# A change to a kernel

A Trainium2 kernel in Tile for eight cores. Each change is traced through the code before it is run; then its result is given, and at the end why.

## The inputs

From the reference program:

~~~python
kernel_name = 'mk_sandwich_d1_jaxref_r4_e464f4'
def setup_float32(seed: int=0):
    np.random.seed(seed)
    _w = jnp.asarray
    def _L0_attn_setup():
        import jax, jax.numpy as jnp
        import numpy as np
        EPS = 1e-06
        N_HEADS = 16
        def _stable_softmax(x):
            x_max = jax.lax.stop_gradient(jnp.max(x, axis=-1, keepdims=True))
            exp_x = jnp.exp(jnp.clip(x - x_max, -50.0, 50.0))
            return exp_x / (jnp.sum(exp_x, axis=-1, keepdims=True) + EPS)
        key = jax.random.key(0)
        k1, k2, k3 = jax.random.split(key, 3)
        B, S, D = (2, 512, 256)
        x = jax.random.normal(k1, (B, S, D), dtype=jnp.float32)
        Wqkv = jax.random.normal(k2, (3 * D, D), dtype=jnp.float32) * 0.02
        Wout = jax.random.normal(k3, (D, D), dtype=jnp.float32) * (0.02 / np.sqrt(2))
        return {'x': x, 'Wqkv': Wqkv, 'Wout': Wout}
    _L0_attn_in = _L0_attn_setup()
    def _L0_ffn_setup():
        import jax, jax.numpy as jnp
        import numpy as np
        D_IN, D_HID = (256, 1024)
        def _ternary(key, shape):
            return jax.random.randint(key, shape, -1, 2).astype(jnp.float32)
        def _tlin(x, w, s):
            return jnp.einsum('bsi,oi->bso', x, w) * s
        key = jax.random.key(0)
        ks = jax.random.split(key, 12)
        inv = lambda fan: 1.0 / np.sqrt(fan).astype(np.float32)
        return {'x': jax.random.normal(ks[0], (4, 512, D_IN), dtype=jnp.float32), 'w1_w': _ternary(ks[1], (D_HID, D_IN)), 'w1_s': jax.random.uniform(ks[2], (D_HID,), dtype=jnp.float32) * inv(D_IN), 'w2_w': _ternary(ks[3], (D_HID, D_IN)), 'w2_s': jax.random.uniform(ks[4], (D_HID,), dtype=jnp.float32) * inv(D_IN), 'h1_w': _ternary(ks[5], (D_HID, D_HID)), 'h1_s': jax.random.uniform(ks[6], (D_HID,), dtype=jnp.float32) * inv(D_HID), 'h2_w': _ternary(ks[7], (D_HID, D_HID)), 'h2_s': jax.random.uniform(ks[8], (D_HID,), dtype=jnp.float32) * inv(D_HID), 'w3_w': _ternary(ks[9], (D_IN, D_HID)), 'w3_s': jax.random.uniform(ks[10], (D_IN,), dtype=jnp.float32) * inv(D_HID)}
    _L0_ffn_in = _L0_ffn_setup()
    _d = {'L0_attn_x': _L0_attn_in['x'], 'L0_attn_Wqkv': _L0_attn_in['Wqkv'], 'L0_attn_Wout': _L0_attn_in['Wout'], 'L0_ffn_w1_w': _L0_ffn_in['w1_w'], 'L0_ffn_w1_s': _L0_ffn_in['w1_s'], 'L0_ffn_w2_w': _L0_ffn_in['w2_w'], 'L0_ffn_w2_s': _L0_ffn_in['w2_s'], 'L0_ffn_h1_w': _L0_ffn_in['h1_w'], 'L0_ffn_h1_s': _L0_ffn_in['h1_s'], 'L0_ffn_h2_w': _L0_ffn_in['h2_w'], 'L0_ffn_h2_s': _L0_ffn_in['h2_s'], 'L0_ffn_w3_w': _L0_ffn_in['w3_w'], 'L0_ffn_w3_s': _L0_ffn_in['w3_s']}
    _x0 = _d['L0_attn_x']
    _d['L0_attn_x'] = jax.random.normal(jax.random.fold_in(jax.random.key(0), 1), (4, 1024, 256), dtype=_x0.dtype)
    del _x0
    return _d
def setup_inputs():
    return {k: jnp.asarray(v).astype(jnp.bfloat16) for k, v in setup_float32(0).items()}
~~~

## The kernel

This version passes the check below.

~~~python
import contextlib
import concourse.bass as bass
import concourse.tile as tile
from concourse import mybir
BF = mybir.dt.bfloat16
F32 = mybir.dt.float32
ALU = mybir.AluOpType
ACT = mybir.ActivationFunctionType
PSUM = bass.MemoryType.PSUM
ET = mybir.EngineType
def input_shard_spec():
    return {"L0_attn_x": (("core_a", "core_b"), None, None)}
def kernel(tc, ins, outs):
    with contextlib.ExitStack() as es:
        Kernel(tc, ins, outs[0], es).run()
SB = (3, 2)
MC = 4
class Kernel:
    def __init__(self, tc, ins, out, es):
        self.tc, self.nc, self.ins, self.out = tc, tc.nc, ins, out
        pool = lambda **k: es.enter_context(tc.tile_pool(**k))
        self.cp = pool(name="const", bufs=1)
        self.wk = pool(name="work", bufs=2)
        self.pp = pool(name="pt", bufs=3)
        self.ps_s = pool(name="ps_s", bufs=1, space=PSUM)
        self.ps_av = pool(name="ps_av", bufs=1, space=PSUM)
        self.ps_m = pool(name="ps_m", bufs=2, space=PSUM)
    def run(self):
        engines = {ET.PE, ET.Activation, ET.DVE, ET.Pool}
        with self.tc.manual_schedule(engines=engines):
            self.loads()
            self.consts()
            self.main()
            self.gather()
    def loads(self):
        nc, cp, ins = self.nc, self.cp, self.ins
        x = ins["L0_attn_x"][0, :, :]
        self.xs = xs = cp.tile([128, 8, 256], BF, name="xs")
        xv = x.rearrange("(h i p) d -> p i h d", h=2, p=128)
        for i0, n in ((0, 1), (1, 3)):
            for i in range(i0, i0 + n):
                nc.scalar.dma_start(out=xs[:, 2 * i:2 * i + 2, :], in_=xv[:, i, :, :])
        def wT(name, rows, cols):
            t = cp.tile([128, cols // 128, rows], BF, name=name + "T")
            nc.sync.dma_start_transpose(out=t[:], in_=ins[name][:, :])
            return t
        self.wqkvT = wT("L0_attn_Wqkv", 768, 256)
        self.sb = {}
        for n, w in (("w1", 1024), ("w2", 1024), ("h1", 1024), ("h2", 1024), ("w3", 256)):
            t = cp.tile([128, w], BF, name="sb_" + n)
            nc.sync.dma_start(out=t[:], in_=ins[f"L0_ffn_{n}_s"][:].unsqueeze(0).to_broadcast([128, w]))
            self.sb[n] = t
        self.woT = wT("L0_attn_Wout", 256, 256)
        self.raw = {}
        for n, r, c in (("w1", 1024, 256), ("w2", 1024, 256), ("h1", 1024, 1024), ("h2", 1024, 1024), ("w3", 256, 1024)):
            self.raw[n] = wT(f"L0_ffn_{n}_w", r, c)
        self.xo = cp.tile([128, 4, 256], BF, name="xo")
        off = nc.sync.snap(nc.sync.partition_id() % 2 * 512)
        nc.sync.dma_start(out=self.xo[:], in_=x[bass.ds(off, 512), :].rearrange("(t p) d -> p t d", p=128))
        self.half = nc.tensor.snap(nc.tensor.partition_id() % 2)
    def consts(self):
        nc, cp = self.nc, self.cp
        warm = cp.tile([128, 1], F32, name="warm")
        self.ones = cp.tile([128, 512], BF, name="ones")
        nc.vector.memset(self.ones[:], 1.0)
        self.mhalf = cp.tile([128, 1], F32, name="mhalf")
        nc.gpsimd.memset(self.mhalf[:], -0.5)
        nc.scalar.activation(out=warm[:], in_=self.mhalf[:], func=ACT.Exp)
        self.ident = ident = cp.tile([128, 128], BF, name="ident")
        nc.gpsimd.memset(ident[:], 1.0)
        nc.gpsimd.affine_select(out=ident[:], in_=ident[:], compare_op=ALU.is_equal, fill=0.0, base=0, pattern=[[-1, 128]], channel_multiplier=1)
        msk = cp.tile([128, 4, 2], F32, name="msk")
        nc.gpsimd.memset(msk[:], 1.0)
        nc.gpsimd.affine_select(out=msk[:], in_=msk[:], compare_op=ALU.is_ge, fill=0.0, base=0, pattern=[[-32, 4], [-16, 2]], channel_multiplier=1)
        nc.gpsimd.affine_select(out=msk[:], in_=msk[:], compare_op=ALU.is_ge, fill=0.0, base=15, pattern=[[32, 4], [16, 2]], channel_multiplier=-1)
        self.m2 = m2 = cp.tile([128, 2], F32, name="m2")
        nc.gpsimd.tensor_tensor(out=msk[:, 0:2, :], in0=msk[:, 0:2, :], in1=msk[:, 2:4, :], op=ALU.add)
        nc.gpsimd.tensor_tensor(out=m2[:], in0=msk[:, 0, :], in1=msk[:, 1, :], op=ALU.add)
        self.KT = cp.tile([128, 2, 1024], BF, name="KT")
        self.Qm = cp.tile([128, 2, 4, 2, 128], BF, name="Qm")
        self.V = cp.tile([128, 8, 16, 17], BF, name="V")
        nc.gpsimd.memset(self.V[:, :, :, 16:17], 1.0)
        self.xT = cp.tile([128, 2, 1024], BF, name="xT")
    def rstd(self, var, tag):
        r = self.wk.tile([128, 1], F32, name="r" + tag)
        self.nc.vector.tensor_scalar(out=var, in0=var, scalar1=1e-5, scalar2=None, op0=ALU.add)
        self.nc.gpsimd.tensor_tensor(out=r[:], in0=var, in1=self.mhalf[:], op=ALU.pow)
        return r[:]
    def stats(self, src, tag):
        nc, wk = self.nc, self.wk
        st = wk.tile([128, 6], F32, name="st" + tag)
        mv = wk.tile([128, 2], F32, name="mv" + tag)
        nc.vector.bn_stats(out=st[:], in_=src)
        nc.vector.bn_aggr(out=mv[:], in_=st[:])
        return mv[:, 0:1], self.rstd(mv[:, 1:2], tag)
    def p_stats(self, p):
        nc, wk = self.nc, self.wk
        mv = wk.tile([128, 2, 2], F32, name="mv1")
        sts = [wk.tile([128, 6], F32, name=f"st1{h}") for h in range(2)]
        for h in range(2):
            nc.vector.bn_stats(out=sts[h][:], in_=self.xs[:, 2 * p + h, :])
        for h in range(2):
            nc.vector.bn_aggr(out=mv[:, h, :], in_=sts[h][:])
        r = wk.tile([128, 2], F32, name="r1")
        nc.vector.tensor_scalar(out=mv[:, :, 1], in0=mv[:, :, 1], scalar1=1e-5, scalar2=None, op0=ALU.add)
        nc.gpsimd.tensor_tensor(out=r[:], in0=mv[:, :, 1], in1=self.mhalf[:].to_broadcast([128, 2]), op=ALU.pow)
        self.st1[p] = mv, r
    def p_norm(self, p):
        nc = self.nc
        mv, r = self.st1.pop(p)
        xn = self.wk.tile([128, 2, 256], BF, name="xn")
        pT = self.ps_m.tile([128, 2, 2, 128], BF, name="pm")
        for h in range(2):
            nc.vector.tensor_scalar(out=xn[:, h, :], in0=self.xs[:, 2 * p + h, :], scalar1=mv[:, h, 0:1], scalar2=r[:, h:h + 1], op0=ALU.subtract, op1=ALU.mult)
            for d in range(2):
                nc.tensor.transpose(out=pT[:, h, d, :], in_=xn[:, h, d * 128:(d + 1) * 128], identity=self.ident[:])
        self.pT[p] = pT
    def xT_of(self, p, d):
        return self.xT[:, d, :].rearrange("p (h t) -> p h t", h=2)[:, :, p * 128:(p + 1) * 128]
    def p_xT(self, p):
        self.nc.vector.tensor_copy(out=self.xT[:].rearrange("p d (h t) -> p h d t", h=2)[:, :, :, p * 128:(p + 1) * 128], in_=self.pT.pop(p)[:])
    def p_k(self, p):
        nc, W = self.nc, self.wqkvT
        pk = self.ps_m.tile([128, 2, 2, 128], F32, name="pm")
        for g in range(2):
            for d in range(2):
                nc.tensor.matmul(pk[:, g, :, :], lhsT=W[:, d, 256 + g * 128:256 + (g + 1) * 128], rhs=self.xT_of(p, d), start=d == 0, stop=d == 1)
        o = self.KT[:, :, p * 256:(p + 1) * 256].rearrange("p g (h t) -> p g h t", h=2)
        if p == 0:
            nc.scalar.copy(out=o, in_=pk[:])
        else:
            nc.vector.tensor_copy(out=o, in_=pk[:])
    def p_q(self, b):
        nc, W = self.nc, self.wqkvT
        pq = self.ps_m.tile([128, 2, 128], F32, name="pm")
        for d in range(2):
            rhs = self.xT[:, d, bass.ds(self.half * 512 + b * 128, 128)]
            for g in range(2):
                nc.tensor.matmul(pq[:, g, :], lhsT=W[:, d, g * 128:(g + 1) * 128], rhs=rhs, start=d == 0 and g == 0, stop=d == 1, skip_group_check=True)
        nc.vector.tensor_tensor(out=self.Qm[:, :, b, :, :], in0=pq[:].unsqueeze(2).to_broadcast([128, 2, 2, 128]),
                                in1=self.m2[:].unsqueeze(1).unsqueeze(3).to_broadcast([128, 2, 2, 128]), op=ALU.mult)
    def p_v(self, p):
        nc = self.nc
        pv = self.ps_m.tile([128, 2, 16, 16], F32, name="pm")
        for h in range(2):
            for d in range(2):
                nc.tensor.matmul(pv[:, h, :, :], lhsT=self.xT[:, d, h * 512 + p * 128:h * 512 + (p + 1) * 128], rhs=self.wqkvT[:, d, 512:768], start=d == 0, stop=d == 1)
        nc.vector.tensor_copy(out=self.V[:, 2 * p:2 * p + 2, :, 0:16], in_=pv[:])
    def prescale(self):
        for n in ("w1", "w2", "h1", "h2", "w3"):
            t = self.raw[n]
            for k in range(t.shape[1]):
                self.nc.vector.tensor_tensor(out=t[:, k, :], in0=t[:, k, :], in1=self.sb[n][:], op=ALU.mult)
                yield
    def s_unit(self, u, warm=0):
        nc = self.nc
        cs = self.units[u]
        n = len(cs)
        s = self.ps_s.tile([128, SB[u % 2], 512], F32, name=f"s{u % 2}")
        for _ in range(warm):
            nc.tensor.matmul(s[:, 0, 0:256], lhsT=self.ident[:], rhs=self.ones[:, 0:256], start=True, stop=True)
        for g in range(2):
            for i, (b, kt, j) in enumerate(cs):
                nc.tensor.matmul(s[:, i, g * 256:(g + 1) * 256], lhsT=self.KT[32 * j:32 * j + 32, g, kt * 128:(kt + 1) * 128],
                                 rhs=self.Qm[32 * j:32 * j + 32, g, b, :, :], start=True, stop=True)
        return s
    def exp_unit(self, u, s):
        n = len(self.units[u])
        P = self.pp.tile([128, 3, 2, 2, 128], BF, name="P")
        self.nc.scalar.activation(out=P[:, 0:n].rearrange("p a b c d -> p (a b c d)"), in_=s[:, 0:n].rearrange("p a b -> p (a b)"), func=ACT.Exp, scale=0.25)
        return P
    def av_combo(self, P, i, b, kt, j):
        nc = self.nc
        if kt == 0 and j == 0:
            self.av = self.ps_av.tile([128, 512], F32, name="av")[:, 0:272].rearrange("p (h d) -> p h d", d=17)
        for g in range(2):
            for h in range(2):
                H = g * 8 + 2 * j + h
                nc.tensor.matmul(self.av[:, H, :], lhsT=P[:, i, g, h, :], rhs=self.V[:, kt, H, :], start=(kt == 0 and j == 0 and g == 0 and h == 0),
                                 stop=(kt == 7 and j == 3 and g == 1 and h == 1), skip_group_check=True)
    def post(self, b, av):
        nc, wk, ps = self.nc, self.wk, self.ps_m
        den = wk.tile([128, 16], F32, name="den")
        nc.vector.tensor_scalar(out=den[:], in0=av[:, :, 16], scalar1=1e-6, scalar2=None, op0=ALU.add)
        rden = wk.tile([128, 16], F32, name="rden")
        nc.vector.reciprocal(out=rden[:], in_=den[:])
        o = wk.tile([128, 16, 16], BF, name="o")
        nc.vector.tensor_tensor(out=o[:], in0=av[:, :, 0:16], in1=rden[:].unsqueeze(2).to_broadcast([128, 16, 16]), op=ALU.mult)
        yield
        pT = ps.tile([128, 2, 128], BF, name="pm")
        of = o[:].rearrange("p h d -> p (h d)")
        for d in range(2):
            nc.tensor.transpose(out=pT[:, d, :], in_=of[:, d * 128:(d + 1) * 128], identity=self.ident[:])
        oT = wk.tile([128, 2, 128], BF, name="oT")
        nc.vector.tensor_copy(out=oT[:], in_=pT[:])
        yield
        pa = ps.tile([128, 256], F32, name="pm")
        for d in range(2):
            nc.tensor.matmul(pa[:], lhsT=oT[:, d, :], rhs=self.woT[:, d, :], start=d == 0, stop=d == 1)
        mu, r = self.stats(pa[:], "2")
        t = wk.tile([128, 256], F32, name="t2")
        nc.vector.tensor_scalar(out=t[:], in0=pa[:], scalar1=mu, scalar2=r, op0=ALU.subtract, op1=ALU.mult)
        x1 = wk.tile([128, 256], F32, name="x1", bufs=3)
        nc.vector.tensor_tensor(out=x1[:], in0=t[:], in1=self.xo[:, b, :], op=ALU.add)
        mu, r = self.stats(x1[:], "3")
        xn = wk.tile([128, 256], BF, name="xn3")
        nc.vector.tensor_scalar(out=xn[:], in0=x1[:], scalar1=mu, scalar2=r, op0=ALU.subtract, op1=ALU.mult)
        yield
        yield
        pT = ps.tile([128, 2, 128], BF, name="pm")
        for d in range(2):
            nc.tensor.transpose(out=pT[:, d, :], in_=xn[:, d * 128:(d + 1) * 128], identity=self.ident[:])
        x1T = wk.tile([128, 2, 128], BF, name="x1T", bufs=3)
        nc.vector.tensor_copy(out=x1T[:], in_=pT[:])
        self.ready.append((b, x1, x1T))
    def ffn(self, b, x1, x1T):
        nc, wk, ps = self.nc, self.wk, self.ps_m
        R = self.raw
        last = b == 3
        hT = wk.tile([128, 8, 128], BF, name="hT")
        z = wk.tile([128, 8, 2, 128], F32, name="z")
        th = wk.tile([128, 8, 128], F32, name="th")
        def act1(m0, m1):
            nc.scalar.activation(out=th[:, m0:m1, :], in_=z[:, m0:m1, 0, :], func=ACT.Tanh, scale=0.5)
            nc.vector.scalar_tensor_tensor(out=th[:, m0:m1, :], in0=th[:, m0:m1, :], scalar=1.0, in1=z[:, m0:m1, 0, :], op0=ALU.add, op1=ALU.mult)
            nc.vector.scalar_tensor_tensor(out=hT[:, m0:m1, :], in0=th[:, m0:m1, :], scalar=0.5, in1=z[:, m0:m1, 1, :], op0=ALU.mult, op1=ALU.mult)
        for q in range(4):
            p1 = ps.tile([128, 2, 2, 128], F32, name="pm")
            for mi in range(2):
                m = q * 2 + mi
                for w, Wt in enumerate((R["w1"], R["w2"])):
                    for d in range(2):
                        nc.tensor.matmul(p1[:, mi, w, :], lhsT=Wt[:, d, m * 128:(m + 1) * 128], rhs=x1T[:, d, :], start=d == 0, stop=d == 1)
            nc.vector.tensor_copy(out=z[:, q * 2:q * 2 + 2, :, :], in_=p1[:])
            yield 530
            if last:
                act1(q * 2, q * 2 + 2)
        if not last:
            yield self.wait(1)
            act1(0, 8)
        if not last:
            yield self.wait(1)
        cur = hT
        for li, Wt in enumerate((R["h1"], R["h2"])):
            nxt = wk.tile([128, 8, 128], BF, name=f"g{li}")
            pre = None if last else wk.tile([128, 8, 128], F32, name=f"pre{li}")
            for m2 in range(8 // MC):
                p = ps.tile([128, MC, 128], F32, name="pm")
                for m in range(MC):
                    mm = m2 * MC + m
                    for k in range(8):
                        nc.tensor.matmul(p[:, m, :], lhsT=Wt[:, k, mm * 128:(mm + 1) * 128], rhs=cur[:, k, :], start=k == 0, stop=k == 7)
                    if m < MC - 1:
                        yield 530
                o = (nxt if last else pre)[:, m2 * MC:(m2 + 1) * MC, :]
                if last:
                    nc.scalar.activation(out=o, in_=p[:], func=ACT.Gelu)
                else:
                    nc.vector.tensor_copy(out=o, in_=p[:])
                yield 530
            if not last:
                self.pending.append((pre, nxt))
                self.windows += 1
                w = self.windows
                while self.wdone < w:
                    yield self.wait(1)
                yield self.wait(1)
            cur = nxt
        py = ps.tile([128, 256], F32, name="pm")
        for k in range(8):
            nc.tensor.matmul(py[:], lhsT=cur[:, k, :], rhs=R["w3"][:, k, :], start=k == 0, stop=k == 7)
        mu, r = self.stats(py[:], "4")
        t = wk.tile([128, 256], F32, name="t4")
        nc.vector.tensor_scalar(out=t[:], in0=py[:], scalar1=mu, scalar2=r, op0=ALU.subtract, op1=ALU.mult)
        nc.vector.tensor_tensor(out=self.fin[:, b, :], in0=t[:], in1=x1[:], op=ALU.add)
        yield 1060
    def wait(self, n):
        return ("wait", self.u + n)
    def window(self):
        for pre, nxt in self.pending:
            self.nc.scalar.activation(out=nxt[:].rearrange("p a b -> p (a b)"), in_=pre[:].rearrange("p a b -> p (a b)"), func=ACT.Gelu)
            self.wdone += 1
        self.pending = []
    def work(self, quota):
        used = 0
        while self.ready:
            self.workers.append([self.ffn(*self.ready.pop(0)), 0])
        while used < quota:
            run = [w for w in self.workers if w[1] <= self.u]
            if not run:
                return
            c = next(run[0][0], None)
            if c is None:
                self.workers.remove(run[0])
            elif isinstance(c, tuple):
                run[0][1] = c[1]
            else:
                used += c
    def main(self):
        self.fin = self.cp.tile([128, 4, 256], BF, name="fin")
        combos = [(b, kt, j) for b in range(4) for kt in range(8) for j in range(4)]
        self.units = []
        while combos:
            n = SB[len(self.units) % 2]
            self.units.append(combos[:n])
            combos = combos[n:]
        self.ready, self.workers, self.pending, posts = [], [], [], []
        self.windows = self.wdone = 0
        self.st1, nc = {}, self.nc
        scale = self.prescale()
        QUOTA, marks = 1000, [32 + 26, 64 + 26, 96 + 26]
        n = len(self.units)
        warm = self.ps_s.tile([128, SB[1], 512], F32, name="s1")
        for _ in range(12):
            nc.tensor.matmul(warm[:, 0, :], lhsT=self.ones[:, 0:128], rhs=self.ones[:], start=True, stop=True)
        def fill(k):
            for _ in range(k):
                nc.tensor.matmul(warm[:, 0, 0:256], lhsT=self.ones[:, 0:128], rhs=self.ones[:, 0:256], start=True, stop=True)
        self.pT = {}
        self.p_stats(0)
        self.p_norm(0)
        self.p_stats(1)
        fill(2)
        self.p_xT(0)
        self.p_k(0)
        self.p_q(0)
        self.p_norm(1)
        fill(3)
        s = {0: self.s_unit(0)}
        self.p_xT(1)
        st = [(2, self.p_k, 1), (5, self.p_v, 0), (6, self.p_stats, 2), (8, self.p_norm, 2), (8, self.p_xT, 2), (10, self.p_v, 1), (12, self.p_k, 2),
              (12, self.p_stats, 3), (15, self.p_norm, 3), (15, self.p_xT, 3), (16, self.p_v, 2), (20, self.p_k, 3), (23, self.p_v, 3),
              (26, self.p_q, 1), (28, self.p_q, 2), (30, self.p_q, 3)]
        pend, done = [], 0
        for u in range(n):
            self.u = u
            if u + 1 < n:
                s[u + 1] = self.s_unit(u + 1, warm=int(done < 36))
            P = self.exp_unit(u, s.pop(u))
            done = sum(len(c) for c in self.units[:u + 1])
            while st and st[0][0] <= done:
                _, fn, arg = st.pop(0)
                fn(arg)
            posts = [p for p in posts if next(p, 0) != 0]
            todo, pend = pend, [(P, i, *c) for i, c in enumerate(self.units[u])]
            for item in todo:
                self.av_combo(*item)
                if item[3] == 7 and item[4] == 3:
                    posts.append(self.post(item[2], self.av))
                    next(posts[-1])
            if done >= 32:
                next(scale, None)
                next(scale, None)
            if marks and done >= marks[0]:
                marks.pop(0)
                self.window()
            self.work(QUOTA)
        for item in pend:
            self.av_combo(*item)
        posts.append(self.post(3, self.av))
        while posts or self.ready or self.workers:
            self.u += 1
            posts = [p for p in posts if next(p, 0) != 0]
            self.window()
            self.work(QUOTA)
    def gather(self):
        tc, nc = self.tc, self.nc
        fin = self.fin
        every = self.cp.tile([128, 8, 1024], BF, name="every")
        with tc.collective(replica_groups=[list(range(8))], shared_outs=[every[:]], sems=1) as cc:
            (recv,) = cc.sems
            inc = cc.remote_dma_broadcast_einops(every[:], fin[:].rearrange("p b d -> p (b d)"), remote_sem=recv, repeat="R p f -> S p R f")
            cc.wait_inc(recv, inc, acquire=[every[:]])
        o4 = self.out[:, :, :].flatten_outer_dims().rearrange("(r b p) d -> p r b d", p=128, b=4)
        for r in range(8):
            eng = nc.sync if r % 2 == 0 else nc.scalar
            eng.dma_start(out=o4[:, r, :, :], in_=every[:, r, :].rearrange("p (b d) -> p b d", d=256))
~~~

## The check

Each version is built for the chip and then run in the instruction-level simulator with its race detector on. The run must end, and the outputs must be finite and agree with the reference within bounds. A version can fail by a data race, a semaphore race, a deadlock, NaN or inf, wrong values, a read of memory that it has not written, or a refusal by the build. The simulator fills memory that was never written with NaN and refuses most reads of bytes that still belong to an earlier tile. Tile gives a tile its slot at its first write; tiles of one tag take their slots in the order in which the code first writes them, while other ready work may be reordered; a deadlock over slots is found when the kernel is built.

## Change 1, to the kernel above

~~~diff
--- before.py
+++ after.py
@@ -13,18 +13,16 @@
 def kernel(tc, ins, outs):
     with contextlib.ExitStack() as es:
         Kernel(tc, ins, outs[0], es).run()
-SB = (3, 2)
-MC = 4
 class Kernel:
     def __init__(self, tc, ins, out, es):
         self.tc, self.nc, self.ins, self.out = tc, tc.nc, ins, out
         pool = lambda **k: es.enter_context(tc.tile_pool(**k))
         self.cp = pool(name="const", bufs=1)
         self.wk = pool(name="work", bufs=2)
-        self.pp = pool(name="pt", bufs=3)
-        self.ps_s = pool(name="ps_s", bufs=1, space=PSUM)
+        self.pp = pool(name="pt", bufs=6)
+        self.ps_s = pool(name="ps_s", bufs=3, space=PSUM)
         self.ps_av = pool(name="ps_av", bufs=1, space=PSUM)
-        self.ps_m = pool(name="ps_m", bufs=2, space=PSUM)
+        self.ps_m = pool(name="ps_m", bufs=1, space=PSUM)
     def run(self):
         engines = {ET.PE, ET.Activation, ET.DVE, ET.Pool}
         with self.tc.manual_schedule(engines=engines):
@@ -121,23 +119,30 @@
         self.nc.vector.tensor_copy(out=self.xT[:].rearrange("p d (h t) -> p h d t", h=2)[:, :, :, p * 128:(p + 1) * 128], in_=self.pT.pop(p)[:])
     def p_k(self, p):
         nc, W = self.nc, self.wqkvT
-        pk = self.ps_m.tile([128, 2, 2, 128], F32, name="pm")
+        if p == 0:
+            self.kq = self.s_slot()
+            pk = self.kq[:, 0, :].rearrange("p (g h t) -> p g h t", g=2, h=2)
+        else:
+            pk = self.ps_m.tile([128, 2, 2, 128], F32, name="pm")[:]
         for g in range(2):
             for d in range(2):
                 nc.tensor.matmul(pk[:, g, :, :], lhsT=W[:, d, 256 + g * 128:256 + (g + 1) * 128], rhs=self.xT_of(p, d), start=d == 0, stop=d == 1)
         o = self.KT[:, :, p * 256:(p + 1) * 256].rearrange("p g (h t) -> p g h t", h=2)
         if p == 0:
-            nc.scalar.copy(out=o, in_=pk[:])
+            nc.scalar.copy(out=o, in_=pk)
         else:
-            nc.vector.tensor_copy(out=o, in_=pk[:])
+            nc.vector.tensor_copy(out=o, in_=pk)
     def p_q(self, b):
         nc, W = self.nc, self.wqkvT
-        pq = self.ps_m.tile([128, 2, 128], F32, name="pm")
+        if b == 0:
+            pq = self.kq[:, 1, 0:256].rearrange("p (g t) -> p g t", g=2)
+        else:
+            pq = self.ps_m.tile([128, 2, 128], F32, name="pm")[:]
         for d in range(2):
             rhs = self.xT[:, d, bass.ds(self.half * 512 + b * 128, 128)]
             for g in range(2):
                 nc.tensor.matmul(pq[:, g, :], lhsT=W[:, d, g * 128:(g + 1) * 128], rhs=rhs, start=d == 0 and g == 0, stop=d == 1, skip_group_check=True)
-        nc.vector.tensor_tensor(out=self.Qm[:, :, b, :, :], in0=pq[:].unsqueeze(2).to_broadcast([128, 2, 2, 128]),
+        nc.vector.tensor_tensor(out=self.Qm[:, :, b, :, :], in0=pq.unsqueeze(2).to_broadcast([128, 2, 2, 128]),
                                 in1=self.m2[:].unsqueeze(1).unsqueeze(3).to_broadcast([128, 2, 2, 128]), op=ALU.mult)
     def p_v(self, p):
         nc = self.nc
@@ -147,27 +152,29 @@
                 nc.tensor.matmul(pv[:, h, :, :], lhsT=self.xT[:, d, h * 512 + p * 128:h * 512 + (p + 1) * 128], rhs=self.wqkvT[:, d, 512:768], start=d == 0, stop=d == 1)
         nc.vector.tensor_copy(out=self.V[:, 2 * p:2 * p + 2, :, 0:16], in_=pv[:])
     def prescale(self):
-        for n in ("w1", "w2", "h1", "h2", "w3"):
+        for n in ("w1", "w2", "h1", "h2"):
             t = self.raw[n]
             for k in range(t.shape[1]):
                 self.nc.vector.tensor_tensor(out=t[:, k, :], in0=t[:, k, :], in1=self.sb[n][:], op=ALU.mult)
                 yield
-    def s_unit(self, u, warm=0):
+        t = self.raw["w3"]
+        self.nc.vector.tensor_tensor(out=t[:], in0=t[:], in1=self.sb["w3"][:].unsqueeze(1).to_broadcast([128, 8, 256]), op=ALU.mult)
+    def s_slot(self):
+        return self.ps_s.tile([128, 2, 512], F32, name="s")
+    def s_pair(self, t, warm=0):
         nc = self.nc
-        cs = self.units[u]
-        n = len(cs)
-        s = self.ps_s.tile([128, SB[u % 2], 512], F32, name=f"s{u % 2}")
+        b, kt = divmod(t, 8)
+        ss = [self.s_slot(), self.s_slot()]
         for _ in range(warm):
-            nc.tensor.matmul(s[:, 0, 0:256], lhsT=self.ident[:], rhs=self.ones[:, 0:256], start=True, stop=True)
+            nc.tensor.matmul(ss[0][:, 0, 0:256], lhsT=self.ident[:], rhs=self.ones[:, 0:256], start=True, stop=True)
         for g in range(2):
-            for i, (b, kt, j) in enumerate(cs):
-                nc.tensor.matmul(s[:, i, g * 256:(g + 1) * 256], lhsT=self.KT[32 * j:32 * j + 32, g, kt * 128:(kt + 1) * 128],
+            for j in range(4):
+                nc.tensor.matmul(ss[j // 2][:, j % 2, g * 256:(g + 1) * 256], lhsT=self.KT[32 * j:32 * j + 32, g, kt * 128:(kt + 1) * 128],
                                  rhs=self.Qm[32 * j:32 * j + 32, g, b, :, :], start=True, stop=True)
-        return s
-    def exp_unit(self, u, s):
-        n = len(self.units[u])
-        P = self.pp.tile([128, 3, 2, 2, 128], BF, name="P")
-        self.nc.scalar.activation(out=P[:, 0:n].rearrange("p a b c d -> p (a b c d)"), in_=s[:, 0:n].rearrange("p a b -> p (a b)"), func=ACT.Exp, scale=0.25)
+        return ss
+    def exp_unit(self, s):
+        P = self.pp.tile([128, 2, 2, 2, 128], BF, name="P")
+        self.nc.scalar.activation(out=P[:].rearrange("p a b c d -> p (a b c d)"), in_=s[:].rearrange("p a b -> p (a b)"), func=ACT.Exp, scale=0.25)
         return P
     def av_combo(self, P, i, b, kt, j):
         nc = self.nc
@@ -197,9 +204,10 @@
         pa = ps.tile([128, 256], F32, name="pm")
         for d in range(2):
             nc.tensor.matmul(pa[:], lhsT=oT[:, d, :], rhs=self.woT[:, d, :], start=d == 0, stop=d == 1)
-        mu, r = self.stats(pa[:], "2")
         t = wk.tile([128, 256], F32, name="t2")
-        nc.vector.tensor_scalar(out=t[:], in0=pa[:], scalar1=mu, scalar2=r, op0=ALU.subtract, op1=ALU.mult)
+        nc.vector.tensor_copy(out=t[:], in_=pa[:])
+        mu, r = self.stats(t[:], "2")
+        nc.vector.tensor_scalar(out=t[:], in0=t[:], scalar1=mu, scalar2=r, op0=ALU.subtract, op1=ALU.mult)
         x1 = wk.tile([128, 256], F32, name="x1", bufs=3)
         nc.vector.tensor_tensor(out=x1[:], in0=t[:], in1=self.xo[:, b, :], op=ALU.add)
         mu, r = self.stats(x1[:], "3")
@@ -225,13 +233,13 @@
             nc.vector.scalar_tensor_tensor(out=th[:, m0:m1, :], in0=th[:, m0:m1, :], scalar=1.0, in1=z[:, m0:m1, 0, :], op0=ALU.add, op1=ALU.mult)
             nc.vector.scalar_tensor_tensor(out=hT[:, m0:m1, :], in0=th[:, m0:m1, :], scalar=0.5, in1=z[:, m0:m1, 1, :], op0=ALU.mult, op1=ALU.mult)
         for q in range(4):
-            p1 = ps.tile([128, 2, 2, 128], F32, name="pm")
+            p1 = self.bank(last)[:].rearrange("p (a b c) -> p a b c", a=2, b=2)
             for mi in range(2):
                 m = q * 2 + mi
                 for w, Wt in enumerate((R["w1"], R["w2"])):
                     for d in range(2):
                         nc.tensor.matmul(p1[:, mi, w, :], lhsT=Wt[:, d, m * 128:(m + 1) * 128], rhs=x1T[:, d, :], start=d == 0, stop=d == 1)
-            nc.vector.tensor_copy(out=z[:, q * 2:q * 2 + 2, :, :], in_=p1[:])
+            nc.vector.tensor_copy(out=z[:, q * 2:q * 2 + 2, :, :], in_=p1)
             yield 530
             if last:
                 act1(q * 2, q * 2 + 2)
@@ -243,49 +251,57 @@
         cur = hT
         for li, Wt in enumerate((R["h1"], R["h2"])):
             nxt = wk.tile([128, 8, 128], BF, name=f"g{li}")
-            pre = None if last else wk.tile([128, 8, 128], F32, name=f"pre{li}")
-            for m2 in range(8 // MC):
-                p = ps.tile([128, MC, 128], F32, name="pm")
-                for m in range(MC):
-                    mm = m2 * MC + m
-                    for k in range(8):
-                        nc.tensor.matmul(p[:, m, :], lhsT=Wt[:, k, mm * 128:(mm + 1) * 128], rhs=cur[:, k, :], start=k == 0, stop=k == 7)
-                    if m < MC - 1:
-                        yield 530
-                o = (nxt if last else pre)[:, m2 * MC:(m2 + 1) * MC, :]
-                if last:
-                    nc.scalar.activation(out=o, in_=p[:], func=ACT.Gelu)
-                else:
-                    nc.vector.tensor_copy(out=o, in_=p[:])
-                yield 530
-            if not last:
-                self.pending.append((pre, nxt))
+            if last:
+                banks = [self.bank(last).rearrange("p (m t) -> p m t", m=4) for _ in range(2)]
+                for k in range(8):
+                    for m in range(8):
+                        nc.tensor.matmul(banks[m // 4][:, m % 4, :], lhsT=Wt[:, k, m * 128:(m + 1) * 128], rhs=cur[:, k, :],
+                                         start=k == 0 and m % 4 == 0, stop=k == 7, skip_group_check=True)
+                    yield 530
+                for m in range(0, 8, 2):
+                    nc.scalar.activation(out=nxt[:, m:m + 2, :], in_=banks[m // 4][:, m % 4:m % 4 + 2, :], func=ACT.Gelu)
+            else:
+                pre = wk.tile([128, 8, 128], F32, name=f"pre{li}")
+                for m2 in range(2):
+                    p = self.bank(last).rearrange("p (m t) -> p m t", m=4)
+                    for m in range(4):
+                        mm = m2 * 4 + m
+                        for k in range(8):
+                            nc.tensor.matmul(p[:, m, :], lhsT=Wt[:, k, mm * 128:(mm + 1) * 128], rhs=cur[:, k, :], start=k == 0, stop=k == 7)
+                    nc.vector.tensor_copy(out=pre[:, m2 * 4:(m2 + 1) * 4, :], in_=p)
+                    yield 2120
+                self.pending.append((pre, nxt, li, self.u))
                 self.windows += 1
                 w = self.windows
                 while self.wdone < w:
                     yield self.wait(1)
                 yield self.wait(1)
             cur = nxt
-        py = ps.tile([128, 256], F32, name="pm")
+        py = self.bank(last)[:, 0:256]
         for k in range(8):
-            nc.tensor.matmul(py[:], lhsT=cur[:, k, :], rhs=R["w3"][:, k, :], start=k == 0, stop=k == 7)
-        mu, r = self.stats(py[:], "4")
+            nc.tensor.matmul(py, lhsT=cur[:, k, :], rhs=R["w3"][:, k, :], start=k == 0, stop=k == 7)
         t = wk.tile([128, 256], F32, name="t4")
-        nc.vector.tensor_scalar(out=t[:], in0=py[:], scalar1=mu, scalar2=r, op0=ALU.subtract, op1=ALU.mult)
+        nc.vector.tensor_copy(out=t[:], in_=py)
+        mu, r = self.stats(t[:], "4")
+        nc.vector.tensor_scalar(out=t[:], in0=t[:], scalar1=mu, scalar2=r, op0=ALU.subtract, op1=ALU.mult)
         nc.vector.tensor_tensor(out=self.fin[:, b, :], in0=t[:], in1=x1[:], op=ALU.add)
         yield 1060
+    def bank(self, last):
+        if last:
+            return self.s_slot()[:, 0, :]
+        return self.ps_m.tile([128, 512], F32, name="pm")[:]
     def wait(self, n):
         return ("wait", self.u + n)
     def window(self):
-        for pre, nxt in self.pending:
+        for pre, nxt, _, _ in self.pending:
             self.nc.scalar.activation(out=nxt[:].rearrange("p a b -> p (a b)"), in_=pre[:].rearrange("p a b -> p (a b)"), func=ACT.Gelu)
             self.wdone += 1
         self.pending = []
     def work(self, quota):
-        used = 0
+        self.credit = min(self.credit, 0) + quota
         while self.ready:
             self.workers.append([self.ffn(*self.ready.pop(0)), 0])
-        while used < quota:
+        while self.credit > 0:
             run = [w for w in self.workers if w[1] <= self.u]
             if not run:
                 return
@@ -295,69 +311,58 @@
             elif isinstance(c, tuple):
                 run[0][1] = c[1]
             else:
-                used += c
+                self.credit -= c
     def main(self):
         self.fin = self.cp.tile([128, 4, 256], BF, name="fin")
-        combos = [(b, kt, j) for b in range(4) for kt in range(8) for j in range(4)]
-        self.units = []
-        while combos:
-            n = SB[len(self.units) % 2]
-            self.units.append(combos[:n])
-            combos = combos[n:]
         self.ready, self.workers, self.pending, posts = [], [], [], []
         self.windows = self.wdone = 0
         self.st1, nc = {}, self.nc
         scale = self.prescale()
-        QUOTA, marks = 1000, [32 + 26, 64 + 26, 96 + 26]
-        n = len(self.units)
-        warm = self.ps_s.tile([128, SB[1], 512], F32, name="s1")
-        for _ in range(12):
-            nc.tensor.matmul(warm[:, 0, :], lhsT=self.ones[:, 0:128], rhs=self.ones[:], start=True, stop=True)
+        QUOTA, n = 1450, 32
+        warm = self.s_slot()
         def fill(k):
             for _ in range(k):
                 nc.tensor.matmul(warm[:, 0, 0:256], lhsT=self.ones[:, 0:128], rhs=self.ones[:, 0:256], start=True, stop=True)
+        fill(24)
         self.pT = {}
         self.p_stats(0)
         self.p_norm(0)
         self.p_stats(1)
-        fill(2)
+        fill(3)
         self.p_xT(0)
         self.p_k(0)
         self.p_q(0)
         self.p_norm(1)
         fill(3)
-        s = {0: self.s_unit(0)}
+        s = {0: self.s_pair(0)}
         self.p_xT(1)
-        st = [(2, self.p_k, 1), (5, self.p_v, 0), (6, self.p_stats, 2), (8, self.p_norm, 2), (8, self.p_xT, 2), (10, self.p_v, 1), (12, self.p_k, 2),
-              (12, self.p_stats, 3), (15, self.p_norm, 3), (15, self.p_xT, 3), (16, self.p_v, 2), (20, self.p_k, 3), (23, self.p_v, 3),
-              (26, self.p_q, 1), (28, self.p_q, 2), (30, self.p_q, 3)]
-        pend, done = [], 0
-        for u in range(n):
-            self.u = u
-            if u + 1 < n:
-                s[u + 1] = self.s_unit(u + 1, warm=int(done < 36))
-            P = self.exp_unit(u, s.pop(u))
-            done = sum(len(c) for c in self.units[:u + 1])
-            while st and st[0][0] <= done:
-                _, fn, arg = st.pop(0)
+        steps = {0: [(self.p_k, 1), (self.p_v, 0)], 1: [(self.p_stats, 2), (self.p_norm, 2), (self.p_xT, 2), (self.p_v, 1)], 2: [(self.p_k, 2), (self.p_stats, 3)],
+                 3: [(self.p_norm, 3), (self.p_xT, 3), (self.p_v, 2)], 4: [(self.p_k, 3)], 5: [(self.p_v, 3), (self.p_q, 1)], 6: [(self.p_q, 2)], 7: [(self.p_q, 3)]}
+        pend = []
+        self.u = self.credit = 0
+        def avs():
+            for P, i, b, kt, j in pend:
+                self.av_combo(P, i, b, kt, j)
+            if pend and pend[0][3] == 7:
+                posts.append(self.post(pend[0][2], self.av))
+                next(posts[-1])
+        for t in range(n):
+            self.u = t
+            Ps = [self.exp_unit(x) for x in s.pop(t)]
+            if t + 1 < n:
+                s[t + 1] = self.s_pair(t + 1, warm=4 if t < 12 else 0)
+            posts = [p for p in posts if next(p, 0) != 0]
+            for fn, arg in steps.get(t, ()):
                 fn(arg)
-            posts = [p for p in posts if next(p, 0) != 0]
-            todo, pend = pend, [(P, i, *c) for i, c in enumerate(self.units[u])]
-            for item in todo:
-                self.av_combo(*item)
-                if item[3] == 7 and item[4] == 3:
-                    posts.append(self.post(item[2], self.av))
-                    next(posts[-1])
-            if done >= 32:
+            avs()
+            pend = [(Ps[j // 2], j % 2, *divmod(t, 8), j) for j in range(4)]
+            if t >= 6:
                 next(scale, None)
                 next(scale, None)
-            if marks and done >= marks[0]:
-                marks.pop(0)
+            if any(li == 0 and at < t for _, _, li, at in self.pending):
                 self.window()
             self.work(QUOTA)
-        for item in pend:
-            self.av_combo(*item)
-        posts.append(self.post(3, self.av))
+        avs()
         while posts or self.ready or self.workers:
             self.u += 1
             posts = [p for p in posts if next(p, 0) != 0]
~~~

### Trace

1. The diff in order.
- `SB` and `MC` go. `pp` has 6 bufs, `ps_s` 3, `ps_m` 1.
- `p_k(0)` and `p_q(0)` use banks 0 and 1 of an `s` slot held in `self.kq`.
- `prescale` does `w3` in one broadcast multiply.
- `s_slot`/`s_pair` replace `s_unit`; `exp_unit` takes a two-bank tile.
- `post` and the end of `ffn` copy PSUM to `t` before the statistics.
- `ffn` draws banks from `bank(last)`; the last block's hidden layers run k outside m.
- `pending` entries carry `li` and `self.u`; `work` keeps `self.credit`.
- `main` loops over 32 (b, kt) steps with a `steps` table and `avs()`.

2. PSUM space. Tag `s` is `[128, 2, 512]` F32, 2 banks in 3 slots: 6. `av` takes 1 and `pm` 1. The sum is 8 of 8 banks. `pm` tiles are at most 512 F32 or 512 BF, one bank each. In SBUF, `P` goes from 3 × 3072 = 9216 B to 6 × 2048 = 12288 B, a small growth.

3. Leftover names: is `SB`, `MC`, `self.units` or `s_unit` still read? `exp_unit(self, s)` no longer reads `units`, and the layer loop uses 4 and 8 directly. `window` unpacks four fields and `append((pre, nxt, li, self.u))` gives four. `self.u = self.credit = 0` precedes the first `work`. `avs` reads `pend` from the enclosing scope after each rebinding. No stale name remains.

4. Slots of tag `s` at the start. `warm` is slot A, written by `fill(24)`. `kq` is B. `s_pair(0)` takes C for `ss[0]` and A or B for `ss[1]`; the last `fill(3)` comes before it in PE order, and nobody reads `warm`. At t=0 the exps of pair 0 are issued before `s_pair(1)`, whose tiles need the other of A and B (B is free after the K copy and the `Qm` multiply) and C (free after the first exp). Neither depends on a later PE instruction, so no cycle forms. Later pairs repeat this: exps of t first, then the writes for t+1.

5. Row tiles. `KT[32*j:...]` gives four row tiles. The output `ss[j // 2][:, j % 2, ...]` gives each j its own bank, and g=0 and g=1 of one j share a bank and a row tile. The Trainium skill's PSUM page warns of different row tiles of one tiling mode writing the same bank; here four banks serve four row tiles. The warm matmuls in `ss[0]` contract over all 128 rows, so they are not another 32-row tile. Before a slot takes another j, an exp has read it.

6. `kq`. Bank 0: `p_k(0)` uses `start=d == 0` for each g, and group g=0 has finished before g=1 clears the bits. Bank 1: only d=0, g=0 has start; g=1 finds clear bits and overwrites, and d=1 adds. ACT reads bank 0 while PE and DVE use bank 1, different banks. The slices `[:, 0, :]` (512) and `[:, 1, 0:256]` fit their views.

7. One `pm` slot: is one tile held while another is written? `p_norm(0)` fills it, and `p_xT(0)` empties it before `p_norm(1)`. `p_norm(1)` is followed by `s_pair(0)` and `p_xT(1)`, with no `pm` between. In `steps`, norm and xT are adjacent for 2 and 3. In `post`, each `pm` tile is copied out before a yield. In `ffn` the non-last `p` is filled and copied before `yield 2120`. No holder is left waiting.

8. Does data reach the readers in code order? `s_pair(1)` at t=0 needs `p_k(0)`. `s_pair(2)` at t=1 needs `p_k(1)`, done at t=0. `s_pair(4)` at t=3 needs `p_k(2)`, t=2. `s_pair(6)` at t=5 needs `p_k(3)`, t=4. `avs` at t=3 reads V of kt=2 (`p_v(1)`, t=1); at t=5 kt=4 (`p_v(2)`, t=3); at t=7 kt=6 (`p_v(3)`, t=5). `s_pair(8)` at t=7 reads `Qm` b=1, written at t=5; b=2 and b=3 follow at t=6 and t=7. `p_q(b)` needs `xT_b`, and `xT` 2 and 3 are written at t=1 and t=3. All are before their reads.

9. Prescale. Twenty yields, two per step from t=6: w1 at 6, w2 at 7, h1 at 8–11, h2 at 12–15, w3 at 16. `raw["w3"]` is `[128, 8, 256]` and matches the broadcast. `post(0)` starts in `avs` at t=8 and reaches `ready` at t=12, so w1/w2 are scaled. h1 is used at t=15, h2 at t=19, w3 at t=29. Later calls return None.

10. Worker schedule. Worker 0: q0–q2 at t=12, q3 at 13, act1 at 14, h1 at 15 and 16, pending at 17. At t=18 `at < t` holds and the window writes g0. h2 runs at 19 and 20; pending with li=1 at 21 waits for a li=0 entry. Can that starve? Worker 1 appends li=0 at t=27, so t=28 serves both in append order; `wdone` becomes 3. The tail loop calls `window()` unconditionally.

11. Three live workers against `bufs=2`. Worker 2 starts at t=28 and writes `z`, whose slot from worker 0 was last read at t=14. Worker 0 ends at t=29. Worker 1's h2 runs at t=29 and 31, is served at u=33 and ends at u=34; worker 2's act1 is at 34 and h1 at 35 and 36. Worker 3 starts near u=37, after worker 1's reads of `hT`, `g0` and `g1`. `x1` of b=3 is written at u=33, after worker 0 read its own at t=29. No write stands ahead of the reads it waits for.

12. The last block. Each bank is a separate `s` slot, and by then no `s_pair` is left. `start=k == 0 and m % 4 == 0` clears a whole bank at m=0 and m=4; m=1–3 and 5–7 then overwrite at k=0 and all add from k=1. Does a later start wipe sums? The only other start is in the other bank. The Gelu reads follow all k=7 matmuls, and same-bank accesses of two engines within one tile are serialized. The second layer takes the third slot and one that the first layer's Gelus release; those need only first-layer matmuls.

13. The added copies: PSUM to F32 SBUF on VectorE, then `bn_stats` over 256 elements and an in-place `tensor_scalar` of identical patterns. Legal, with the same values as before.

14. Attention indices: `pend` gives (P, j % 2, b, kt, j), matching the `s` layout `[i, g*256 + h*128 + q]`. `av` for b+1 is first written after `next(posts[-1])` has issued the reads of the old one. The final `avs()` handles t=31 and starts `post(3)`.

15. Weighing. The riskiest new access is the interleaved accumulation in `banks`, closed by one start per bank with `m % 4 == 0` as the first matmul there. Next is the single `pm` slot, closed by each `pm` tile being filled and copied out before the next one is written. No fault was found, so a pass is expected.

Verdict before the run: it passes the check (chance of passing: 88 in 100).

### Result

The version passed the check.

## Why change 1 passed

A near version deadlocked:

~~~text
concourse.bass_interp.DeadlockException: Deadlock detected!
Tile pm_1083 (needed by I-1084, InstMatmult from kernel.py::200) is waiting for a slot of tag 'pm' (without tag= or offset=, a tile's tag is its name) of pool 'ps_m' (bufs=1); all of that tag's slots are held by pm_1052.
If the tiles on a line above must be live at the same time, raise bufs= for their tag or give some of them another tag.
Core 0, ins I-1085, InstMatmult from kernel.py::200 deadlocked waiting for instruction I-1084, InstMatmult from kernel.py::200 to start in instruction I-1085
[cut]
~~~

From that version to this one:

~~~diff
--- before.py
+++ after.py
@@ -269,8 +269,6 @@
                         for k in range(8):
                             nc.tensor.matmul(p[:, m, :], lhsT=Wt[:, k, mm * 128:(mm + 1) * 128], rhs=cur[:, k, :], start=k == 0, stop=k == 7)
-                        if m < 3:
-                            yield 530
                     nc.vector.tensor_copy(out=pre[:, m2 * 4:(m2 + 1) * 4, :], in_=p)
-                    yield 530
+                    yield 2120
                 self.pending.append((pre, nxt, li, self.u))
                 self.windows += 1
@@ -301,8 +299,8 @@
         self.pending = []
     def work(self, quota):
-        used = 0
+        self.credit = min(self.credit, 0) + quota
         while self.ready:
             self.workers.append([self.ffn(*self.ready.pop(0)), 0])
-        while used < quota:
+        while self.credit > 0:
             run = [w for w in self.workers if w[1] <= self.u]
             if not run:
@@ -314,5 +312,5 @@
                 run[0][1] = c[1]
             else:
-                used += c
+                self.credit -= c
     def main(self):
         self.fin = self.cp.tile([128, 4, 256], BF, name="fin")
@@ -342,5 +340,5 @@
                  3: [(self.p_norm, 3), (self.p_xT, 3), (self.p_v, 2)], 4: [(self.p_k, 3)], 5: [(self.p_v, 3), (self.p_q, 1)], 6: [(self.p_q, 2)], 7: [(self.p_q, 3)]}
         pend = []
-        self.u = 0
+        self.u = self.credit = 0
         def avs():
             for P, i, b, kt, j in pend:
~~~

The tightest place is `ps_m`, cut to `bufs=1`, so in this kernel, where `manual_schedule` keeps PE in code order, every `pm` tile must be filled before code writes the next one.

In a block that is not last, `p` gets all 32 matmuls (m 0 to 3, k 0 to 7) and is read by `nc.vector.tensor_copy(out=pre[...], in_=p)` before `yield 2120`. The worker therefore never pauses while it holds the slot.

The near version had `if m < 3: yield 530` inside that loop. By its printed quota test, three yields make 1590, above `QUOTA` 1450, so worker 0 stops at t=15 with three of four groups done. At t=16 it finishes that tile and stops again after two groups of the next. At t=17 `post(1)` writes its transposes into a new `pm`.

Those transposes wait for a slot whose holder needs matmuls that come later in code order, and `manual_schedule` holds PE to that order, hence the deadlock. The message names tag `pm`, `bufs=1` and holder `pm_1052`. By the line numbers in the hunk headers of change 1, `kernel.py::200` is the transpose in `post` that feeds `oT`; the pairing with block 1 is a hand count, since no block is named.

The rule comes from the message, the stated slot order and the `manual_schedule` over PE in `run`. The last block also pauses with tiles held, but those are `s` slots that no `s_pair` wants any more.

On a chip. No chip run of this version is shown, and a pass in the simulator leaves that open.

The trace in hindsight. The forecast was right. Step 7 decided it: "the non-last `p` is filled and copied before `yield 2120`", together with each `post` tile being copied out before a yield. The first of these is what the near version lacked; its `post` was the same.

The recounted schedule holds: worker 0 pends at t=17 and 21, worker 1 starts at t=21 work and pends at 27, worker 2 starts at t=28, and worker 3 at u=37. 

The pass bears out, for the simulator, the interleaved accumulation of step 12, where a wiped sum would have given wrong values. The row-tile argument of step 5 rests on the code, since nothing shown says that the simulator tests for two row tiles in one bank. Step 15 ranked the single `pm` slot only second, though the near run shows it was the live risk.

To carry over. When a PSUM pool is cut to one buffer under generators that interleave, check at every `yield` whether the paused generator still holds an unfinished or unread tile of that tag, and count the quota by hand to see who writes the tag next.
